# Layer-norm statistics for row groups 1 and 2 moved from the scan prologue into its per-engine plan, with the later groups shifted, and one more `me` buffer in the layers

A Trainium2 kernel in Tile, reviewed for correctness before it was run.

## The reference

~~~python
import numpy as np
import jax
import jax.numpy as jnp
def _softmax(x, axis=-1):
    return jax.nn.softmax(x, axis=axis)
def _gelu(x):
    return jax.nn.gelu(x, approximate=True)
def _silu(x):
    return jax.nn.silu(x)
def _sigmoid(x):
    return jax.nn.sigmoid(x)
def _layernorm(x, axis=-1, eps=1e-5):
    m = jnp.mean(x, axis=axis, keepdims=True)
    v = jnp.var(x, axis=axis, keepdims=True)
    return (x - m) / jnp.sqrt(v + eps)
def _scatter_add(tgt, idx, src, axis=0):
    return tgt.at[idx].add(src)
def _segment_sum(src, seg, n):
    return jax.ops.segment_sum(src, seg, n)
kernel_name = 'mk_adj_preln_d4_adj_256_5be0ea'
def setup_inputs(seed: int = 0):
    np.random.seed(seed)
    _w = jnp.asarray
    def _rec_inputs():
        import jax
        import jax.numpy as jnp
        _gk = jax.random.key(seed)
        x = -0.000929 + 1 * jax.random.normal(jax.random.fold_in(_gk, 1), (4096, 256), jnp.float32)
        _a = jax.random.bernoulli(jax.random.fold_in(_gk, 2), 0.000976562, (4096, 4096))
        _a = jnp.logical_or(_a, jnp.swapaxes(_a, -1, -2))
        _a = jnp.logical_or(_a, jnp.eye(4096, dtype=bool))
        adj = _a.astype(jnp.int32)
        return x, adj
    x, adj = _rec_inputs()
    def _L0_gnn_setup():
        import jax, jax.numpy as jnp
        import numpy as np
        N, IN_DIM, OUT_DIM, HEADS = (4096, 256, 256, 4)
        HEAD_DIM = OUT_DIM // HEADS
        key = jax.random.key(seed)
        k1, k2, k3, k4 = jax.random.split(key, 4)
        h = jax.random.normal(k1, (N, IN_DIM), dtype=jnp.float32)
        adj = jax.random.randint(k2, (N, N), 0, 2).astype(jnp.int32)
        idx = jnp.arange(N)
        adj = adj.at[idx, idx].set(1)
        W = jax.random.normal(k3, (IN_DIM, OUT_DIM), dtype=jnp.float32) / np.sqrt(IN_DIM).astype(np.float32)
        a = jax.random.normal(k4, (HEADS, 2 * HEAD_DIM), dtype=jnp.float32) * 0.1
        return {'h': h, 'adj': adj, 'W': W, 'a': a}
    _L0_gnn_all = _L0_gnn_setup()
    _L0_gnn_in = {k: v for k, v in _L0_gnn_all.items() if k in ('W', 'a', )}
    del _L0_gnn_all
    def _L1_gnn_setup():
        import jax, jax.numpy as jnp
        import numpy as np
        NEG_INF = -9000000000000000.0
        key = jax.random.key(seed)
        k1, k2, k3, k4 = jax.random.split(key, 4)
        N, F = (8192, 256)
        node = jax.random.normal(k1, (N, F), dtype=jnp.float32)
        adj = jax.random.randint(k2, (N, N), 0, 2, dtype=jnp.int32)
        W = jax.random.normal(k3, (F, F), dtype=jnp.float32) * (1.0 / np.sqrt(F))
        a = jax.random.normal(k4, (2 * F, 1), dtype=jnp.float32) * (1.0 / np.sqrt(F))
        return {'node': node, 'adj': adj, 'W': W, 'a': a}
    _L1_gnn_all = _L1_gnn_setup()
    _L1_gnn_in = {k: v for k, v in _L1_gnn_all.items() if k in ('W', 'a', )}
    del _L1_gnn_all
    def _L2_gnn_setup():
        import jax, jax.numpy as jnp
        import numpy as np
        IN_FEATURES = 256
        OUT_FEATURES = 256
        HEADS = 4
        F_HEAD = OUT_FEATURES // HEADS
        N = 4096
        key = jax.random.key(seed)
        k_adj, k_in, k_w, k_phi = jax.random.split(key, 4)
        adj = jax.random.randint(k_adj, (N, N), 0, 2, dtype=jnp.int32)
        x = jax.random.normal(k_in, (N, IN_FEATURES), dtype=jnp.float32)
        lim_w = float(np.sqrt(6.0 / (IN_FEATURES + F_HEAD)))
        weights = jax.random.uniform(k_w, (HEADS, IN_FEATURES, F_HEAD), jnp.float32, -lim_w, lim_w)
        biases = jnp.zeros((HEADS, F_HEAD), jnp.float32)
        lim_p = float(np.sqrt(6.0 / (2 * F_HEAD + 1)))
        phis = jax.random.uniform(k_phi, (HEADS, 2 * F_HEAD, 1), jnp.float32, -lim_p, lim_p)
        return {'adj': adj, 'input': x, 'weights': weights, 'biases': biases, 'phis': phis}
    _L2_gnn_all = _L2_gnn_setup()
    _L2_gnn_in = {k: v for k, v in _L2_gnn_all.items() if k in ('weights', 'biases', 'phis', )}
    del _L2_gnn_all
    def _L3_gnn_setup():
        import jax, jax.numpy as jnp
        import numpy as np
        NHEAD = 4
        HEAD_DIM = 64
        def _split_heads(t):
            N = t.shape[0]
            return t.reshape(N, NHEAD, HEAD_DIM).transpose(1, 0, 2)
        key = jax.random.key(seed)
        ks = jax.random.split(key, 8)
        N, D = (8192, 256)
        s = 1.0 / np.sqrt(D)
        return {'x': jax.random.normal(ks[0], (N, D), dtype=jnp.float32), 'edge': jax.random.randint(ks[1], (N, N), 0, 2, dtype=jnp.int32), 'Wq': jax.random.normal(ks[2], (D, D), dtype=jnp.float32) * s, 'bq': jax.random.normal(ks[3], (D,), dtype=jnp.float32) * 0.01, 'Wk': jax.random.normal(ks[4], (D, D), dtype=jnp.float32) * s, 'bk': jax.random.normal(ks[5], (D,), dtype=jnp.float32) * 0.01, 'Wv': jax.random.normal(ks[6], (D, D), dtype=jnp.float32) * s, 'bv': jax.random.normal(ks[7], (D,), dtype=jnp.float32) * 0.01}
    _L3_gnn_all = _L3_gnn_setup()
    _L3_gnn_in = {k: v for k, v in _L3_gnn_all.items() if k in ('Wq', 'bq', 'Wk', 'bk', 'Wv', 'bv', )}
    del _L3_gnn_all
    return {
        "x": x,
        "adj": adj,
        "L0_gnn_W": _L0_gnn_in["W"],
        "L0_gnn_a": _L0_gnn_in["a"],
        "L1_gnn_W": _L1_gnn_in["W"],
        "L1_gnn_a": _L1_gnn_in["a"],
        "L2_gnn_weights": _L2_gnn_in["weights"],
        "L2_gnn_biases": _L2_gnn_in["biases"],
        "L2_gnn_phis": _L2_gnn_in["phis"],
        "L3_gnn_Wq": _L3_gnn_in["Wq"],
        "L3_gnn_bq": _L3_gnn_in["bq"],
        "L3_gnn_Wk": _L3_gnn_in["Wk"],
        "L3_gnn_bk": _L3_gnn_in["bk"],
        "L3_gnn_Wv": _L3_gnn_in["Wv"],
        "L3_gnn_bv": _L3_gnn_in["bv"],
    }
def reference(x, adj, L0_gnn_W, L0_gnn_a, L1_gnn_W, L1_gnn_a, L2_gnn_weights, L2_gnn_biases, L2_gnn_phis, L3_gnn_Wq, L3_gnn_bq, L3_gnn_Wk, L3_gnn_bk, L3_gnn_Wv, L3_gnn_bv):
    import jax
    import jax.numpy as jnp
    def _L0_gnn_ref(h, adj, W, a):
        import jax, jax.numpy as jnp
        import numpy as np
        N, IN_DIM, OUT_DIM, HEADS = (4096, 256, 256, 4)
        HEAD_DIM = OUT_DIM // HEADS
        n = h.shape[0]
        heads, two_d = a.shape
        d = two_d // 2
        Wh = (h @ W).reshape(n, heads, d)
        s_i = jnp.einsum('nhd,hd->nh', Wh, a[:, :d])
        s_j = jnp.einsum('nhd,hd->nh', Wh, a[:, d:])
        e = s_i[:, None, :] + s_j[None, :, :]
        e = jax.nn.leaky_relu(e, negative_slope=0.2)
        e = jnp.where((adj == 0)[:, :, None], -jnp.inf, e)
        alpha = jax.nn.softmax(e, axis=1)
        out = jnp.einsum('ijh,jhd->ihd', alpha, Wh).reshape(n, heads * d)
        return jax.nn.elu(out)
    def _L1_gnn_ref(node, adj, W, a):
        import jax, jax.numpy as jnp
        import numpy as np
        NEG_INF = -9000000000000000.0
        h = node @ W
        Fdim = W.shape[0]
        s1 = h @ a[:Fdim, 0]
        s2 = h @ a[Fdim:, 0]
        e = jax.nn.leaky_relu(s1[:, None] + s2[None, :], negative_slope=0.01)
        e = jnp.where(adj > 0, e, jnp.float32(NEG_INF))
        att = jax.nn.softmax(e, axis=1)
        return h + att @ node
    def _L2_gnn_ref(adj, input, weights, biases, phis):
        import jax, jax.numpy as jnp
        import numpy as np
        IN_FEATURES = 256
        OUT_FEATURES = 256
        HEADS = 4
        F_HEAD = OUT_FEATURES // HEADS
        N = 4096
        x_prime = jnp.einsum('nd,hdf->hnf', input, weights) + biases[:, None, :]
        phi_src = phis[:, :F_HEAD, 0]
        phi_dst = phis[:, F_HEAD:, 0]
        s_src = jnp.einsum('hnf,hf->hn', x_prime, phi_src)
        s_dst = jnp.einsum('hnf,hf->hn', x_prime, phi_dst)
        S = s_src[:, :, None] + s_dst[:, None, :]
        S = jax.nn.leaky_relu(S, negative_slope=0.2)
        mask = adj.astype(jnp.float32) + jnp.eye(N, dtype=jnp.float32) > 0
        S_masked = jnp.where(mask[None, :, :], S, jnp.float32(-1000000000.0))
        attention = jax.nn.softmax(S_masked, axis=-1)
        h = jnp.einsum('hij,hjf->hif', attention, x_prime)
        h_concat = jnp.transpose(h, (1, 0, 2)).reshape(N, HEADS * F_HEAD)
        return h_concat
    def _L3_gnn_ref(x, edge, Wq, bq, Wk, bk, Wv, bv):
        import jax, jax.numpy as jnp
        import numpy as np
        NHEAD = 4
        HEAD_DIM = 64
        def _split_heads(t):
            N = t.shape[0]
            return t.reshape(N, NHEAD, HEAD_DIM).transpose(1, 0, 2)
        q = _split_heads(x @ Wq + bq)
        k = _split_heads(x @ Wk + bk)
        v = _split_heads(x @ Wv + bv)
        mask = (edge.T.astype(jnp.float32) - 1.0) * 10000.0
        scores = jnp.einsum('hnd,hmd->hnm', q, k) / np.sqrt(HEAD_DIM)
        scores = scores + mask[None, :, :]
        attn = jax.nn.softmax(scores, axis=-1)
        ctx = jnp.einsum('hnm,hmd->hnd', attn, v)
        return ctx.transpose(1, 0, 2).reshape(x.shape[0], NHEAD * HEAD_DIM)
    h = jnp.maximum(_layernorm(x, axis=-1), 0.0)
    x = x + _L0_gnn_ref(h, adj, L0_gnn_W, L0_gnn_a)
    h = jnp.maximum(_layernorm(x, axis=-1), 0.0)
    x = x + _L1_gnn_ref(h, adj, L1_gnn_W, L1_gnn_a)
    h = jnp.maximum(_layernorm(x, axis=-1), 0.0)
    x = x + _L2_gnn_ref(adj, h, L2_gnn_weights, L2_gnn_biases, L2_gnn_phis)
    h = jnp.maximum(_layernorm(x, axis=-1), 0.0)
    x = x + _L3_gnn_ref(h, adj, L3_gnn_Wq, L3_gnn_bq, L3_gnn_Wk, L3_gnn_bk, L3_gnn_Wv, L3_gnn_bv)
    return x
_drawn_inputs = setup_inputs
def setup_inputs(seed=0):
    import zlib
    import numpy as np
    out = dict(_drawn_inputs(seed))
    spreads = {'L2_gnn_biases': (0.0, 0.1)}
    factors = {'L3_gnn_bq': 64.0, 'L3_gnn_bk': 64.0, 'L3_gnn_bv': 8.0}
    for name, (base, spread) in spreads.items():
        noise = np.random.default_rng([zlib.crc32(name.encode()), seed]).standard_normal(out[name].shape)
        drawn = base * np.exp(spread * noise) if base else spread * noise
        out[name] = jnp.asarray(drawn.astype(out[name].dtype))
    for name, factor in factors.items():
        out[name] = (out[name] * factor).astype(out[name].dtype)
    return out
~~~

## The kernel before

This version passed the check below.

Parts that the change does not touch are left out, as marked.

~~~python
from contextlib import ExitStack
import concourse.bass as bass
import concourse.tile as tile
from concourse import mybir
from concourse.bass import ts
from concourse.masks import make_identity
from concourse._compat import with_exitstack
F32 = mybir.dt.float32
F16 = mybir.dt.float16
BF16 = mybir.dt.bfloat16
I32 = mybir.dt.int32
AF = mybir.ActivationFunctionType
ALU = mybir.AluOpType
AX = mybir.AxisListType
PSUM = bass.MemoryType.PSUM
DRAM = bass.MemoryType.DRAM
P = 128
D = 256
KC = D // P
IB = 512
SUB = IB // P
JG = 4
EPS = 1e-5
NEG = -(2.0**100)
TO_L3 = 1e4 * 2.0**-100
LAG = 3
U32 = mybir.dt.uint32
F8 = mybir.dt.float8e4
CH = 256
TOPK = 24
CAPS = [
# ... lines 32 to 34 left out
KEPT = 15
MORE = CAPS[0] - KEPT
MARK = 8192.0
FAR = -1e30
W = 264
WL = W + TOPK
ORDER = [b for k in range(16) for b in (k, 31 - k)]
LATE = [
# ... lines 43 to 45 left out
RING = 36 * 512
AT_ONCE = 8
EARLY = 6
OWN = 2 * D + 12
ROW = OWN + TOPK + 4
RAW = 8
AHEAD = 4
BOUND = 4900.0
class Sparse:
# ... lines 55 to 59 left out
    def run(self, w0, a0, w1, a1, w2, b2, phi2, wq, bq, wk, bk, wv, bv):
        tc, nc = self.tc, self.nc
        with ExitStack() as ctx:
            const = self.const = ctx.enter_context(tc.tile_pool(name="s_const", bufs=1))
            self.dram = ctx.enter_context(tc.tile_pool(name="s_dram", bufs=1, space=DRAM))
            self.work = ctx.enter_context(tc.tile_pool(name="s_work", bufs=1))
            nc.scalar.preload_act_table_set("natural_log_exp_and_others")
            E = mybir.EngineType
# ... lines 68 to 71 left out
    def constants(self):
        nc, const = self.nc, self.const
        self.ident = const.tile([P, P], F32, name="s_ident")
        make_identity(nc, self.ident)
        self.ident_bf = const.tile([P, P], BF16, name="s_ident_bf")
        nc.vector.tensor_copy(self.ident_bf, self.ident)
        self.mark = const.tile([P, P], BF16, name="s_mark")
        nc.vector.tensor_scalar(self.mark, self.ident, MARK, None, ALU.mult)
        self.below = const.tile([P, P], BF16, name="s_below")
        ones = self.ones = const.tile([P, P], BF16, name="s_ones")
# ... lines 82 to 87 left out
        self.eps = const.tile([P, 1], F32, name="s_eps")
        nc.vector.memset(self.eps, EPS)
        self.over = self.const.tile([P, 1], F32, name="s_over_mark")
        nc.vector.memset(self.over, -MARK)
        self.none = self.const.tile([P, 1], F32, name="s_none_n")
        nc.vector.memset(self.none, float(n))
    def load_w(self, name, w):
        w_sb = self.const.tile([P, KC, D], F32, name=f"s_w_{name}")
# ... lines 96 to 104 left out
    def extended(self, name, w, a, H, bias=None):
        nc, const = self.nc, self.const
        per = D // H
        we = const.tile([P, KC, W], F32, name=f"s_we_{name}")
# ... lines 109 to 117 left out
        ab = self.work.tile([P, 2, H, per], F32, name=f"s_a_{name}", tag="ab", bufs=2)
# ... lines 119 to 124 left out
        if bias is not None:
            be = const.tile([P, W], F32, name=f"s_be_{name}")
# ... lines 127 to 131 left out
        for i, r in enumerate(rows):
            if i and H == 4:
                yield
            for k, at in ((1, D), (0, D + H)):
                pr = self.work.tile([P, H, per], F32, name=f"s_wa_{name}_{i}_{k}", tag="wa")
# ... lines 137 to 141 left out
    def weights(self):
        nc, const = self.nc, self.const
        w1, a1, w2, b2, phi2, wq, bq, wk, bk, wv, bv = self.given
        second = self.extended("l1", w1, a1, 1)
        next(second)
        yield
        third = self.extended("l2", w2, phi2, 4, bias=b2)
        next(third)
        self.we1, _ = next(second)
        yield
        for made in third:
# ... lines 153 to 155 left out
        self.wkv = const.tile([P, KC, 2 * D], F32, name="s_wkv")
        nc.sync.dma_start(out=self.wkv[:, :, 0:D], in_=wk.rearrange("(c p) f -> p c f", p=P))
        nc.sync.dma_start(out=self.wkv[:, :, D:], in_=wv.rearrange("(c p) f -> p c f", p=P))
        self.bqkv = const.tile([P, 3 * D], F32, name="s_bqkv")
# ... lines 160 to 165 left out
    def tables(self):
        nc = self.nc
        self.tab = []
        for l in range(3):
            t = self.dram.tile([self.n + 1, WL if l == 1 else W], F32, name=f"s_tab{l}")
            self.tab.append(t)
        self.tab.append(self.dram.tile([self.n + 1, 2 * D], F32, name="s_tab3"))
        self.placed = self.dram.tile([self.n, ROW], F32, name="s_placed")
        raw = lambda name: self.pool.tile([P, self.n // 4], F32, name=name, tag="raw", bufs=RAW)
# ... lines 175 to 184 left out
    def lists(self, w0, a0):
        tc, nc, nt, n = self.tc, self.nc, self.nt, self.n
        self.ok = self.const.tile([P, 8], F32, name="s_ok")
        nc.vector.memset(self.ok, 1.0)
        with ExitStack() as ctx:
            self.pool = ctx.enter_context(tc.tile_pool(name="s_scan", bufs=2))
            self.pacc = ctx.enter_context(tc.tile_pool(name="s_macc", bufs=4, space=PSUM))
            self.pp = ctx.enter_context(tc.tile_pool(name="s_mp", bufs=3, space=PSUM))
            self.pe = ctx.enter_context(tc.tile_pool(name="s_me", bufs=1, space=PSUM))
            self.top = self.pool.tile([P, nt, TOPK], F32, name="s_top", bufs=1)
            self.sums = self.pool.tile([P, nt, 4], F32, name="s_sums", bufs=1)
            self.keep = self.pool.tile([P, nt, ROW], F32, name="s_keep", bufs=1)
            self.ids = self.keep[:, :, OWN:].bitcast(U32)
            self.scan(w0, a0)
    def scan(self, w0, a0):
        nc, nt, n = self.nc, self.nt, self.n
        halves, groups = 2 * nt, nt // 4
        raw, low = {}, {}
        state = {"load": 0, "cast": 0}
        def load(upto):
            while state["load"] < min(upto, 4 * nt):
                q = state["load"]
                raw[q] = self.pool.tile([P, n // 4], I32, name=f"s_raw_{q}", tag="raw", bufs=RAW)
# ... lines 208 to 211 left out
        def cast(upto):
            while state["cast"] < min(upto, 4 * nt):
                q = state["cast"]
                r, h = divmod(q, 4)
                if h == 0:
                    low[r] = self.pool.tile([P, n], F8, name=f"s_low_{r}", tag="low", bufs=5)
# ... lines 218 to 220 left out
                )
                state["cast"] += 1
        self.ident = self.const.tile([P, P], F32, name="s_ident")
        make_identity(nc, self.ident)
        self.eps = self.const.tile([P, 1], F32, name="s_eps")
        nc.vector.memset(self.eps, EPS)
        self.over = self.const.tile([P, 1], F32, name="s_over_mark")
        nc.vector.memset(self.over, -MARK)
        self.none = self.const.tile([P, 1], F32, name="s_none_n")
        nc.vector.memset(self.none, float(n))
        xl = lambda g: self.keep[:, 4 * g : 4 * (g + 1), 0:D]
        bring = lambda g: nc.sync.dma_start(
            out=xl(g),
            in_=self.x_in[4 * g * P : 4 * (g + 1) * P, :].rearrange("(t p) d -> p t d", p=P),
        )
        norms, scale = {}, {}
        def stats(g, k):
            if k == 0:
                norms[g] = self.norms_of(self.pool, xl(g), 4, f"t{g}")
            next(norms[g])
        def scaled(g):
            scale[g] = next(norms[g])
        bring(0)
        first = self.extended("l0", w0, a0, 4)
        next(first)
        self.tables()
        load(4)
# ... lines 248 to 251 left out
        for g in range(3):
            for k in range(4):
                stats(g, k)
            next(norms[g])
            scaled(g)
            cast(2 * g + 2)
            if g == 0:
                *_, (self.we0, _) = first
        later = self.weights()
        next(later)
        todo = {e: {} for e in ("act", "pe", "dve", "pool")}
        def plan(engine, at, *work):
            todo[engine].setdefault(at, []).extend(work)
        def run(engine, at):
            for work in todo[engine].pop(at, ()):
                work()
        def table(u):
            rn = scale[u // 2]
            h = self.pool.tile([P, 2, D], F32, name=f"s_h_t{u}", tag="h", bufs=2)
# ... lines 271 to 277 left out
            pt = self.pp.tile([P, IB], F32, tag="ps", name=f"s_pt_t{u}")
# ... lines 279 to 282 left out
            ht = self.pool.tile([P, 2, KC, P], F32, name=f"s_ht_t{u}", tag="ht", bufs=2)
            nc.scalar.copy(ht, pt.rearrange("p (k c r) -> p k c r", k=2, c=KC))
            yield
            ps = [self.times(ht[:, k], self.we0, W, f"t0_{2 * u + k}") for k in range(2)]
            yield
            for k in range(2):
                nc.scalar.copy(self.keep[:, 2 * u + k, D : D + W], ps[k])
            yield
        for u in range(2 * groups):
            stages = table(u)
            step = lambda stages=stages: next(stages)
            for engine, after in (("act", 0), ("pe", 1), ("act", 2), ("pe", 4), ("act", 5)):
                plan(engine, 2 * u + after, step)
        for g in range(3, groups):
            begin = 4 * (g - 3)
            for k in range(4):
                plan("dve", begin + k, lambda g=g, k=k: stats(g, k))
            plan("act", begin + 6, lambda g=g: next(norms[g]))
            plan("dve", begin + 8, lambda g=g: scaled(g))
        for r in range(nt):
            plan("act", 8 * (r + 1) + 2, lambda r=r: self.number(r))
        whole, last = [], 0
        for j in range(nt // 2):
            begin = max(4 * (10 + j), 16 * (j + 1) + 3)
            stages = self.early(j)
            step = lambda stages=stages: next(stages)
            plan("pool", begin, step)
            last = max(last + 13 if j else begin + 24, begin + 17)
            plan("dve", last, step)
            for k in range(3):
                plan("dve", last + 2 + k, step)
            for k in range(EARLY + 1):
                plan("pe", last + 6 + 2 * k, step)
            plan("act", last + 2 * EARLY + 8, step)
            whole.append(last + 2 * EARLY + 8)
        counted = 4 * (halves - 7)
        sorting = self.sort()
        plan("pe", counted, lambda: next(sorting))
        plan("dve", counted + 1, lambda: next(sorting))
        placed = 0
        end = max(whole)
        for at in range(end + 1):
            t, s = divmod(at, 4)
            r, half = divmod(t, 2)
            if s == 0:
                g = t - 3
                if 0 <= g < groups:
                    nc.sync.dma_start(
                        out=self.tab[0][4 * g * P : 4 * (g + 1) * P, :].rearrange(
# ... lines 332 to 334 left out
                    )
                if t + 3 < groups:
                    bring(t + 3)
                if 2 <= t < 7:
                    next(later, None)
            if s in (0, 2):
                load(state["cast"] + RAW)
                cast(2 * t + 4 + min(10, max(0, t - 8)) + s // 2 + 1)
            run("act", at)
            run("pe", at)
            if t < halves:
                if s == 0 and half == 0:
                    cand = self.pool.tile(
# ... lines 348 to 350 left out
                if s == 3 and half == 1:
                    self.merge(r, cand)
            run("dve", at)
            run("pool", at)
            if t > halves - 6 and not nt // 2 * 16 <= at < nt // 2 * 16 + 4:
# ... lines 356 to 363 left out
    def constants(self):
        nc, const, pool = self.nc, self.const, self.pool
        nt, n = self.nt, self.n
        self.ident_bf = const.tile([P, P], BF16, name="s_ident_bf")
        nc.vector.tensor_copy(self.ident_bf, self.ident)
        self.mark = const.tile([P, P], BF16, name="s_mark")
        nc.vector.tensor_scalar(self.mark, self.ident, MARK, None, ALU.mult)
        G = n // IB
        of = [self.ident[:, k : k + 1] for k in range(3)]
        either = pool.tile([P, 2], F32, name="s_either", bufs=1)
        nc.vector.tensor_tensor(either[:, 0:1], of[0], of[1], ALU.add)
        nc.vector.tensor_scalar(either[:, 1:2], of[1], float(CH), None, ALU.mult)
        place = pool.tile([P, 2, CH], F32, name="s_place", bufs=1)
# ... lines 377 to 380 left out
        places = self.places = const.tile([P, IB], BF16, name="s_places")
# ... lines 382 to 385 left out
        tall = pool.tile([P, G], F32, name="s_tall", bufs=1)
# ... lines 387 to 390 left out
        short = pool.tile([P, G], F32, name="s_short", bufs=1)
        nc.vector.tensor_scalar(short, tall, of[2], either[:, 0:1], ALU.mult, ALU.add)
        stands = self.stands = const.tile([P, G, P], BF16, name="s_stands")
        nc.vector.tensor_copy(stands, short.unsqueeze(2).to_broadcast([P, G, P]))
        nc.gpsimd.memset(self.ids, n)
        own = pool.tile([P, nt], F32, name="s_own", bufs=1)
# ... lines 397 to 401 left out
        self.below = const.tile([P, P], BF16, name="s_below")
        ones = self.ones = const.tile([P, P], BF16, name="s_ones")
# ... lines 404 to 409 left out
    def marks(self, r, g, lo, cand):
        nc = self.nc
        pt = self.pacc.tile([P, IB], F32, tag="acc", name=f"s_pt_{r}_{g}")
# ... lines 413 to 428 left out
    def number(self, r):
        nc, n = self.nc, self.n
        a = self.pool.tile([P, TOPK - 1], F32, name=f"s_ids_{r}", tag="ids")
# ... lines 432 to 435 left out
    def early(self, j):
        nc, pool = self.nc, self.pool
        E, H = EARLY, 4
        two = self.keep[:, 2 * j : 2 * j + 2, :]
        g = pool.tile([P, 2, E, W], F32, name=f"s_g_{j}", tag="g", bufs=3)
# ... lines 441 to 447 left out
        e = pool.tile([P, 2, E + 1, H], F32, name=f"s_ee_{j}", tag="ee", bufs=2)
# ... lines 449 to 459 left out
        p = self.pe.tile([P, 2, E + 1, H], F32, name=f"s_pe_{j}", tag="p", bufs=1)
# ... lines 461 to 463 left out
        me = pool.tile([P, 2, D], F32, name=f"s_mee_{j}", tag="mee", bufs=2)
        nc.vector.tensor_tensor(
            me.rearrange("p u (h d) -> p u h d", h=H),
            two[:, :, D : 2 * D].rearrange("p u (h d) -> p u h d", h=H),
            p[:, :, E, :].unsqueeze(3).to_broadcast([P, 2, H, D // H]), ALU.mult,
# ... lines 469 to 476 left out
        acc = self.pp.tile([P, IB], F32, name=f"s_ae_{j}", tag="ps")
        acc = acc.rearrange("p (u d) -> p u d", u=2)
        nc.tensor.matmul(acc, lhsT=self.ident, rhs=me, start=True, stop=False)
        yield
        for k in range(E):
# ... lines 482 to 487 left out
    def norms_of(self, pool, x, m, name):
        nc = self.nc
        mv = pool.tile([P, m, 2], F32, name=f"s_mv_{name}", tag=f"mv{m}", bufs=2)
        for k in range(m):
            st = pool.tile([P, 6], F32, name=f"s_st_{name}_{k}", tag="st", bufs=3)
# ... lines 493 to 496 left out
        y = pool.tile([P, 3, m], F32, name=f"s_y_{name}", tag=f"y{m}", bufs=2)
# ... lines 498 to 503 left out
        rn = pool.tile([P, 2 * m], F32, name=f"s_rn_{name}", tag=f"rn{m}", bufs=2)
# ... lines 505 to 511 left out
    def sort(self):
        nc, nt = self.nc, self.nt
        lst = self.pool
        wide = lambda name: lst.tile([P, self.n // 4], F32, name=name, tag="raw", bufs=RAW)
        edges = self.edges = lst.tile([P, nt], F32, name="s_edges", bufs=1)
        nc.vector.tensor_reduce(edges, self.sums, AX.X, ALU.add)
        deg = lst.tile([P, nt], F32, name="s_deg", bufs=1)
        nc.vector.tensor_scalar(deg, edges, -1.0, float(TOPK), ALU.add, ALU.min)
        nc.vector.tensor_scalar(deg, deg, 0.0, None, ALU.max)
        Q = TOPK + 1
        num = lst.tile([P, Q], F32, name="s_num", bufs=1)
# ... lines 523 to 528 left out
        hot = lst.tile([P, Q, nt], BF16, name="s_hot", bufs=1)
# ... lines 530 to 535 left out
        total = [self.pp.tile([P, IB], F32, tag="ps", name=f"s_total{a}") for a, _ in parts]
        rank = [self.pacc.tile([P, IB], F32, tag="acc", name=f"s_rank{a}") for a, _ in parts]
# ... lines 538 to 554 left out
        posf = lst.tile([P, nt], F32, name="s_posf", bufs=1)
        nc.vector.tensor_reduce(posf, place.rearrange("p (q t) -> p t q", q=Q), AX.X, ALU.add)
        self.pos = lst.tile([P, nt], U32, name="s_pos", bufs=1)
# ... lines 558 to 560 left out
    def to_place(self, t):
# ... lines 562 to 567 left out
        tc.add_manual_dep(
# ... lines 569 to 575 left out
    def checks(self):
        nc, nt, ok, top, lst = self.nc, self.nt, self.ok, self.top, self.pool
        lim = lst.tile([P, TOPK], F32, name="s_lim", bufs=1)
# ... lines 579 to 582 left out
        over = lst.tile([P, TOPK], F32, name="s_over", bufs=1)
        nc.vector.tensor_tensor(over, self.ran[:, 0:TOPK, nt - 1], lim, ALU.is_le)
        nc.vector.tensor_reduce(ok[:, 3:4], over, AX.X, ALU.min)
        some = lst.tile([P, self.n // 4], F32, name="s_some", tag="raw", bufs=RAW)
        some = some[:, : nt * TOPK].rearrange("p (t k) -> p t k", t=nt)
        nc.vector.tensor_scalar(some, top, MARK, None, ALU.is_gt)
        have = lst.tile([P, nt], F32, name="s_have", bufs=1)
# ... lines 590 to 596 left out
    def reload(self):
# ... lines 598 to 600 left out
        near = self.near = self.big.tile([P, nt, 32], U32, name="s_near")
        for a, b in ((0, 2), (nt - 2, nt), (2, nt - 2)):
# ... lines 603 to 606 left out
            if a == 0:
                for i in self.sent:
                    tc.add_manual_dep(
# ... lines 610 to 617 left out
        self.own_f = self.big.tile([P, nt], F32, name="s_own_f")
        nc.vector.tensor_copy(self.own_f, near[:, :, TOPK])
        where = self.big.tile([P, nt], F32, name="s_place_of")
# ... lines 621 to 625 left out
        self.away = self.big.tile([P, nt, TOPK], F32, name="s_away")
# ... lines 627 to 630 left out
    def share_place(self):
        nc, big, work, n = self.nc, self.big, self.work, self.n
        near = self.near[:, 0, KEPT : CAPS[0]]
        some = work.tile([P, MORE], BF16, name="s_some_more")
        nc.vector.tensor_scalar(some, near, float(n), None, ALU.is_lt)
        ps = self.pp.tile([P, IB], F32, tag="ps", name="s_ps_more")
# ... lines 637 to 642 left out
        of = work.tile([P, MORE + 4], F32, name="s_of_more")
# ... lines 644 to 653 left out
        many = work.tile([P, 1], F32, name="s_many_more")
        nc.vector.tensor_reduce(many, some, AX.X, ALU.add)
        i = work.tile([P, P], F32, name="s_i_more")
# ... lines 657 to 660 left out
        own = work.tile([P, 1], F32, name="s_p_more")
# ... lines 662 to 665 left out
        num = work.tile([P, MORE], F32, name="s_num_more")
# ... lines 667 to 671 left out
        past = work.tile([P, P], F32, name="s_past_more")
        nc.vector.tensor_scalar(past, i, 0.0, None, ALU.is_ge)
        self.to_edge = big.tile([P, P], F32, name="s_to_edge")
        nc.vector.scalar_tensor_tensor(self.to_edge, i, many, past, ALU.is_lt, ALU.mult)
        pt = self.pp.tile([P, IB], F32, tag="ps", name="s_pt_more")
        nc.tensor.transpose(pt[:, 0:P], self.to_edge, self.ident)
        self.to_row = big.tile([P, P], F32, name="s_to_row")
        nc.scalar.copy(self.to_row, pt[:, 0:P])
        pe = self.pp.tile([P, IB], F32, tag="ps", name="s_pe_more")
        nc.tensor.matmul(pe[:, : MORE + 4], lhsT=self.to_edge, rhs=of, start=True, stop=True)
        edge = self.edge = big.tile([P, MORE + 4], F32, name="s_edge")
# ... lines 683 to 685 left out
        self.which = big.tile([P, MORE], F32, name="s_which")
        nc.vector.tensor_scalar(self.which, num, own, valid, ALU.is_equal, ALU.mult)
        self.half = big.tile([P, MORE], F32, name="s_half")
        nc.vector.tensor_scalar(self.half, self.which, 0.5, None, ALU.mult)
        nc.vector.tensor_tensor(edge[:, 0:MORE], edge[:, 0:MORE], self.which, ALU.mult)
        self.none = big.tile([P, 1], F32, name="s_none_more")
        nc.vector.tensor_scalar(self.none, valid, -1.0, 1.0, ALU.mult, ALU.add)
        row = work.tile([P, 1], F32, name="s_row_more")
        nc.vector.tensor_reduce(row, edge[:, 0:MORE], AX.X, ALU.add)
        self.far = big.tile([P, 1], U32, name="s_far_more")
        nc.vector.scalar_tensor_tensor(self.far, self.none, float(n), row, ALU.mult, ALU.add)
    def more_scores(self, l, mine, ge, e):
        nc, pool, H = self.nc, self.pool, 1 if l == 1 else 4
        ps = self.pp.tile([P, IB], F32, tag="ps", name=f"s_ps_src_{l}")
        s = pool.tile([P, 4], F32, name=f"s_s_more_{l}", tag="s_more", bufs=1)[:, 0:H]
# ... lines 701 to 712 left out
        if l == 1:
            eq = pool.tile([P, TOPK - 1], F32, name="s_eq_more", tag="eq_more", bufs=1)
# ... lines 715 to 721 left out
        to = pool.tile([P, MORE, 4], F32, name=f"s_to_{l}", tag="to", bufs=1)[:, :, 0:H]
# ... lines 723 to 726 left out
        back = self.pp.tile([P, IB], F32, tag="ps", name=f"s_back_{l}")
# ... lines 728 to 733 left out
    def more_rows(self, l, p, ge):
        nc, pool, H = self.nc, self.pool, 1 if l == 1 else 4
        v0 = 0 if l < 3 else D
        own = pool.tile([P, MORE, 4], F32, name=f"s_pm_{l}", tag="pm", bufs=1)[:, :, 0:H]
        nc.scalar.copy(own, p[:, KEPT : CAPS[0], :])
        ps = self.pp.tile([P, IB], F32, tag="ps", name=f"s_ps_more_{l}")
# ... lines 740 to 742 left out
        to = pool.tile([P, MORE, 4], F32, name=f"s_by_{l}", tag="to", bufs=1)[:, :, 0:H]
# ... lines 744 to 746 left out
        s = pool.tile([P, 4], F32, name=f"s_by_more_{l}", tag="s_more", bufs=1)[:, 0:H]
# ... lines 748 to 751 left out
    def normed(self, pool, xt, name, into=None):
# ... lines 753 to 757 left out
        if h is None:
            h = pool.tile([P, D], F32, name=f"s_h_{name}", tag="h", bufs=2)
        self.nc.scalar.activation(h, xt, AF.Relu, bias=rn[:, 1:2], scale=rn[:, 0:1])
        yield h
    def turned(self, pool, h, name):
        nc = self.nc
        ht = pool.tile([P, KC, P], F32, name=f"s_ht_{name}", tag="ht", bufs=3)
        pt = self.pp.tile([P, IB], F32, tag="ps", name=f"s_pht_{name}")
# ... lines 766 to 770 left out
    def times(self, ht, w, width, name):
        ps = self.pp.tile([P, IB], F32, tag="ps", name=f"s_ps_{name}")
# ... lines 773 to 793 left out
    def layers(self):
        tc, nc, nt = self.tc, self.nc, self.nt
        with ExitStack() as ctx:
            big = self.big = ctx.enter_context(tc.tile_pool(name="s_big", bufs=1))
            self.pacc = ctx.enter_context(tc.tile_pool(name="s_pacc", bufs=4, space=PSUM))
            shares = ctx.enter_context(tc.tile_pool(name="s_pe", bufs=1, space=PSUM))
            self.pp = ctx.enter_context(tc.tile_pool(name="s_pp", bufs=3, space=PSUM))
            self.turns = 0
            self.shares = shares.tile([P, IB], F32, name="s_shares")
            rx = self.all = big.tile([P, nt, D + WL], F32, name="s_rx")
# ... lines 804 to 808 left out
            self.ring = big.tile([P, RING], F32, name="s_ring")
            self.eself = big.tile([P, nt, 4], F32, name="s_eself")
            self.norms = big.tile([P, 2, nt], F32, name="s_norms")
            self.both = big.tile([P, nt + 1], F32, name="s_both")
            with tc.manual_schedule():
                self.reload()
                with tc.tile_pool(name="s_late", bufs=2) as self.pool:
                    self.late()
                self.pool = ctx.enter_context(tc.tile_pool(name="s_main", bufs=2))
# ... lines 818 to 822 left out
    def late(self):
# ... lines 824 to 859 left out
        def scores(i):
# ... lines 861 to 863 left out
            e = pool.tile([P, 2 * 9 * H], F32, name=f"s_e_0_{i}", tag="e0", bufs=3)
# ... lines 865 to 875 left out
            top = pool.tile([P, 2, H], F32, name=f"s_m_0_{i}", tag="m0", bufs=3)[:, :m, :]
# ... lines 877 to 884 left out
        def weigh(i):
            m, K = size(i)
            early, before = part(i, D, 2 * D), part(i, OWN - H, OWN)
            tot = pool.tile([P, 2, H], F32, name=f"s_t_0_{i}", tag="t0", bufs=3)[:, :m, :]
            me = pool.tile([P, 2, D], F32, name=f"s_me_0_{i}", tag="me0", bufs=4)[:, :m, :]
# ... lines 890 to 892 left out
            else:
                p = exps.pop(i)
                by_head = p.rearrange("p n k h -> p n h k")
                was = pool.tile([P, 2, H], F32, name=f"s_was_{i}", tag="was", bufs=2)[:, :m, :]
# ... lines 897 to 911 left out
            acc = self.pacc.tile([P, 2, D], F32, tag="acc", name=f"s_acc_0_{i}")[:, :m, :]
# ... lines 913 to 928 left out
        def settle(i):
            m, _ = size(i)
            xt, acc = part(i, 0, D), sums.pop(i)
            ex = pool.tile([P, 2, D], F32, name=f"s_ex_{i}", tag="ex", bufs=2)[:, :m, :]
# ... lines 933 to 949 left out
            pt = self.pp.tile([P, IB], F32, tag="ps", name=f"s_pht_0_{i}")
# ... lines 951 to 954 left out
            ht = pool.tile([P, 2, KC, P], F32, name=f"s_ht_0_{i}", tag="ht0", bufs=2)
# ... lines 956 to 961 left out
            for u in range(m):
                nc.vector.tensor_tensor(xt[:, u, :], xt[:, u, :], ps[u][:, 0:D], ALU.add)
                nc.scalar.copy(part(i, 2 * D, D + W)[:, u, :], ps[u][:, D:W])
            nc.scalar.copy(part(i, D + W, D + WL), self.near[:, first : first + m, 0:TOPK])
            for b in LATE[i]:
                if pending:
# ... lines 968 to 973 left out
        def go_on(i):
            if 0 <= i < len(LATE):
                if i not in steps:
                    steps[i] = settle(i)
                next(steps[i])
        for i in range(len(LATE) + 3):
            fill(i)
# ... lines 981 to 992 left out
    def layer(self, l):
# ... lines 994 to 999 left out
        def fill(i):
            nonlocal at
            while todo and nt - len(todo) <= i + AHEAD:
                j = todo[0]
                K = self.slots(l, j)
# ... lines 1005 to 1012 left out
                if l == 3:
                    vs[j] = self.pool.tile([P, D], F32, name=f"s_vself_{j}", tag="vself", bufs=5)
# ... lines 1015 to 1023 left out
        def settle(c, parts=(0, 1)):
            if 0 in parts and c in sums:
                behind[c] = self.settle(l, c, sums.pop(c), made)
                next(behind[c])
            if 1 in parts and c in behind:
                next(behind[c])
        def norm(d):
            if l < 3 and d in behind:
                turning[d] = self.turned(self.pool, next(behind.pop(d)), f"{l + 1}_{d}")
                next(turning[d])
        def product(d):
            if d in turning:
                rows[d] = self.advance(l + 1, d, next(turning.pop(d)), made)
                next(rows[d])
        def third(d):
            if d in rows:
                next(rows.pop(d), None)
            for send in made:
                self.send(*send)
            made.clear()
        S, N = (0, 1) if l == 1 else (1, 2)
# ... lines 1045 to 1065 left out
    def scores(self, l, b, mine, g):
        nc, pool = self.nc, self.pool
        H = 1 if l == 1 else 4
        G = self.slots(l, b)
        K = CAPS[b]
        more = b == 0
        e = pool.tile([P, TOPK, H], F32, name=f"s_e_{l}_{b}", tag="e", bufs=3)
# ... lines 1073 to 1106 left out
        top = pool.tile([P, H], F32, name=f"s_m_{l}_{b}", tag="m", bufs=3)
# ... lines 1108 to 1111 left out
        if l == 1:
            p = pool.tile([P, TOPK, H], F32, name=f"s_p_{l}_{b}", tag="p", bufs=2)
# ... lines 1114 to 1117 left out
    def mutual(self, b, g):
        nc, pool = self.nc, self.pool
        K = self.slots(1, b)
        eq = pool.tile([P, CAPS[0], TOPK - 1], BF16, name=f"s_eq_{b}", tag="eq", bufs=1)
# ... lines 1122 to 1124 left out
        has = pool.tile([P, CAPS[0]], F32, name=f"s_has_{b}", tag="has", bufs=1)
# ... lines 1126 to 1130 left out
    def weigh(self, l, b, me, g, p):
        nc, pool = self.nc, self.pool
        H = 1 if l == 1 else 4
        G = self.slots(l, b)
        K = CAPS[b]
        more = b == 0
        tot = pool.tile([P, H], F32, name=f"s_t_{l}_{b}", tag="t", bufs=3)
# ... lines 1138 to 1144 left out
        both = self.pacc.tile([P, 2, D], F32, tag="acc", name=f"s_acc_{l}_{b}")
        acc = both[:, 0, :]
        self.turns += 1
        if l == 1:
            if more:
                rows = self.more_rows(l, p, g[:, KEPT + 1, :])
                by_edge = self.pp.tile([P, IB], F32, tag="ps", name="s_by_edge")[:, 0:D]
                nc.tensor.matmul(by_edge, lhsT=self.to_row, rhs=rows, start=True, stop=True)
            nc.vector.tensor_scalar(acc, me, p[:, K, :], None, ALU.mult)
            for k in range(G):
                nc.vector.scalar_tensor_tensor(
# ... lines 1156 to 1162 left out
        if full:
            mev = pool.tile([P, D], F32, name=f"s_me_{l}_{b}", tag="me", bufs=3)
            nc.vector.tensor_scalar(mine, mine, 0.5, None, ALU.mult)
        else:
            mev = g[:, G, v0 : v0 + D]
        nc.vector.tensor_tensor(
            mev.rearrange("p (h d) -> p h d", h=H), me.rearrange("p (h d) -> p h d", h=H),
            mine.unsqueeze(2).to_broadcast([P, H, D // H]), ALU.mult,
        )
        if full:
            nc.tensor.matmul(
                both, lhsT=self.ident, rhs=mev.unsqueeze(1).to_broadcast([P, 2, D]),
                start=True, stop=False,
            )
# ... lines 1177 to 1194 left out
    def settle(self, l, b, acc, made):
# ... lines 1196 to 1198 left out
        if l == 3:
            y = pool.tile([P, D], F32, name=f"s_out_{b}", tag="out", bufs=3)
# ... lines 1201 to 1208 left out
    def advance(self, l, b, ht, made):
# ... lines 1210 to 1218 left out
        else:
# ... lines 1220 to 1222 left out
            kv = pool.tile([P, 2 * D], F32, name=f"s_kv_{b}", tag="kv", bufs=3)
# ... lines 1224 to 1228 left out
            qk = pool.tile([P, 4, 64], F32, name=f"s_qk_{b}", tag="qk", bufs=2)
# ... lines 1230 to 1234 left out
            for k, v in ((0, q), (1, kv[:, 0:D])):
                junk = pool.tile([P, D], F32, name=f"s_sq_{b}_{k}", tag="sq", bufs=1)
                nc.scalar.activation(
                    junk, v, AF.Square, accum_out=self.norms[:, k, b : b + 1]
                )
    def verdict(self):
# ... lines 1241 to 1243 left out
        nm = pool.tile([P, 2], F32, name="s_nm")
        nc.vector.tensor_reduce(nm, self.norms, AX.X, ALU.max)
        low = pool.tile([P, 1], F32, name="s_okmin")
        nc.vector.tensor_reduce(low, ok, AX.X, ALU.min)
        tr = self.pp.tile([P, IB], F32, tag="ps", name="s_tr")
        for k, v in enumerate((nm[:, 0:1], nm[:, 1:2], low)):
            nc.tensor.transpose(tr[0:1, ts(k, P)], v, self.ident)
        r = pool.tile([1, 4], F32, name="s_r")
# ... lines 1252 to 1258 left out
        bad = pool.tile([1, 1], I32, name="s_bad")
        nc.vector.tensor_scalar(bad, r[:, 0:1], -1.0, 1.0, ALU.mult, ALU.add)
        return nc.values_load(bad[0:1, 0:1], min_val=0, max_val=1)
class Net:
    def __init__(self, ctx, tc, x, adj, out):
# ... lines 1264 to 1268 left out
        const = ctx.enter_context(tc.tile_pool(name="const", bufs=1))
        self.const = const
        self.big = ctx.enter_context(tc.tile_pool(name="big", bufs=1))
        self.dram = ctx.enter_context(tc.tile_pool(name="dram", bufs=1, space=DRAM))
        self.pacc = ctx.enter_context(tc.tile_pool(name="pacc", bufs=4, space=PSUM))
        self.pp = ctx.enter_context(tc.tile_pool(name="pp", bufs=4, space=PSUM))
        self.ident = const.tile([P, P], F32, name="ident")
        make_identity(nc, self.ident)
        self.ident_bf = const.tile([P, P], BF16, name="ident_bf")
        nc.vector.tensor_copy(self.ident_bf, self.ident)
        self.ident_h = const.tile([P, P], F16, name="ident_h")
        nc.vector.tensor_copy(self.ident_h, self.ident)
        self.off_diag = const.tile([P, P], BF16, name="off_diag")
        nc.vector.tensor_scalar(self.off_diag, self.ident, -1.0, 1.0, ALU.mult, ALU.add)
        self.sel = const.tile([8, 8, P], F32, name="sel")
# ... lines 1284 to 1286 left out
        self.x = self.big.tile([P, self.nt, D], F32, name="x_sb")
# ... lines 1288 to 1292 left out
        self.mask = self.dram.tile([self.n, self.n], BF16, name="mask_d")
        self.mask_t = self.dram.tile([self.n, self.n], BF16, name="mask_t_d")
        self.load_masks(adj)
    def psum(self, name):
        return self.pp.tile([P, IB], F32, tag="ps", name=name)
    def load_masks(self, adj):
        nc, tc = self.nc, self.tc
        per = 8
        with tc.tile_pool(name="mload", bufs=2) as pool:
            for b in range(self.nb):
                cols = pool.tile([P, self.nt, IB], BF16, name=f"mcols_{b}", tag="mcols")
                for s in range(SUB):
                    it = b * SUB + s
                    raw = pool.tile([P, self.n], I32, name=f"adj_{it}", tag="adj")
                    nc.sync.dma_start(out=raw, in_=adj[ts(it, P), :])
                    row = pool.tile([P, self.n], BF16, name=f"mrow_{it}", tag="mrow")
                    nc.vector.tensor_scalar(row, raw, 0.0, NEG, ALU.is_equal, ALU.mult)
                    nc.sync.dma_start(out=self.mask[ts(it, P), :], in_=row)
                    for j0 in range(0, self.nt, per):
                        k = min(per, self.nt - j0)
                        pt = self.pp.tile([P, per, P], BF16, tag="ps", name=f"mt_{it}_{j0}")
# ... lines 1314 to 1322 left out
    def norm_stats(self, pool, name):
        nc, nt = self.nc, self.nt
        mv = pool.tile([P, nt, 2], F32, name=f"mv_{name}")
        for t in range(nt):
            st = pool.tile([P, 6], F32, name=f"st_{name}_{t}", tag="st", bufs=4)
            nc.vector.bn_stats(st, self.x[:, t, :])
            nc.vector.bn_aggr(mv[:, t, :], st)
        std = pool.tile([P, nt], F32, name=f"std_{name}")
        nc.vector.tensor_scalar(std, mv[:, :, 1], EPS, None, ALU.add)
        nc.scalar.activation(std, std, AF.Sqrt)
        rstd = pool.tile([P, nt], F32, name=f"rstd_{name}")
        nc.vector.reciprocal(rstd, std)
        nmr = pool.tile([P, nt], F32, name=f"nmr_{name}")
        nc.vector.scalar_tensor_tensor(nmr, mv[:, :, 0], -1.0, rstd, ALU.mult, ALU.mult)
        return rstd, nmr
    def h_chunk(self, pool, rstd, nmr, g, name, into=None):
        nc = self.nc
        hs = []
        for s in range(SUB):
            t = g * SUB + s
            if into is None:
                h = pool.tile([P, D], F32, name=f"h_{name}_{t}", tag="h", bufs=2 * SUB)
# ... lines 1345 to 1350 left out
        ht = pool.tile([P, KC, IB], F32, name=f"ht_{name}_{g}", tag="ht", bufs=2)
# ... lines 1352 to 1365 left out
    def rows(self, pool, cols, b, k, name):
# ... lines 1367 to 1370 left out
        r = pool.tile([8, IB], F32, name=f"row_{name}_{b}", tag="rows", bufs=2)
# ... lines 1372 to 1377 left out
    def finish(self, pool, acc, b, name, elu=False, store=False):
        nc = self.nc
        tr = []
        for h in range(4):
            a = pool.tile([65, IB], F32, name=f"fa_{name}_{b}_{h}", tag="fa", bufs=4)
            nc.scalar.copy(a, acc[h][:65, :])
            tr.append(a)
        for s in range(SUB):
# ... lines 1386 to 1390 left out
            rec = pool.tile([P, 4], F32, name=f"rec_{name}_{t}", tag="rec", bufs=2)
            nc.vector.reciprocal(rec, pv[:, :, 64])
            o = pool.tile([P, 4, 64], F32, name=f"o_{name}_{t}", tag="o", bufs=2)
# ... lines 1394 to 1398 left out
            if elu:
                e = pool.tile([P, D], F32, name=f"e_{name}_{t}", tag="e", bufs=2)
# ... lines 1401 to 1411 left out
    def graph_attention(self, name, w, a, heads, slope, bias=None, elu=False, loops=False):
        nc, tc, nt, n = self.nc, self.tc, self.nt, self.n
        H = heads
        per = D // H
        with ExitStack() as ctx:
            keep = ctx.enter_context(tc.tile_pool(name=f"keep_{name}", bufs=1))
            vals = self.big.tile([P, nt, 260], F32, tag="vals", name=f"vals_{name}")
            src = keep.tile([P, nt, H], F32, name=f"src_{name}")
            dst = keep.tile([P, nt, H], F32, name=f"dst_{name}")
            top = keep.tile([P, nt, H], F32, name=f"top_{name}")
# ... lines 1422 to 1426 left out
            with tc.tile_pool(name=f"max_{name}", bufs=1) as mp:
                drow = mp.tile([P, H, n], F32, name=f"drow_{name}")
                with tc.tile_pool(name=f"prep_{name}", bufs=1) as pool:
                    w_sb = pool.tile([P, KC, D], F32, name=f"w_{name}")
# ... lines 1431 to 1438 left out
                    a_sb = pool.tile([P, 2, H, per], F32, name=f"a_{name}")
# ... lines 1440 to 1443 left out
                    if bias is not None:
                        b_sb = pool.tile([P, 4, 64], F32, name=f"b_{name}")
                        nc.sync.dma_start(out=b_sb, in_=bias.partition_broadcast(P))
                    rstd, nmr = self.norm_stats(pool, name)
                    for g in range(self.nb):
# ... lines 1449 to 1451 left out
                        for s in range(SUB):
# ... lines 1453 to 1461 left out
                            else:
                                wt = pool.tile([P, D], F32, name=f"wt_{name}_{t}", tag="wt", bufs=3)
# ... lines 1464 to 1468 left out
                            for k, to in ((0, src), (1, dst)):
                                pr = pool.tile(
# ... lines 1471 to 1477 left out
                for t in range(nt):
                    m = mp.tile([P, n], BF16, name=f"m_{name}_{t}", tag="m", bufs=2)
# ... lines 1480 to 1484 left out
                    for h in range(H):
                        junk = mp.tile([P, n], BF16, name=f"junk_{name}_{t}_{h}", tag="junk")
# ... lines 1487 to 1490 left out
            z = keep.tile([P, nt, H], F32, name=f"z_{name}")
            nc.vector.tensor_tensor(z, src, top, ALU.add)
            nc.vector.scalar_tensor_tensor(z, z, slope, z, ALU.mult, ALU.max)
            ab = keep.tile([P, nt, 2 * H], F32, name=f"ab_{name}")
# ... lines 1495 to 1498 left out
            dst_hi = keep.tile([P, nt, H], F32, name=f"dst_hi_{name}")
            nc.vector.tensor_scalar(dst_hi, dst, 1.0 - slope, None, ALU.mult)
            dst_lo = keep.tile([P, nt, H], F32, name=f"dst_lo_{name}")
            nc.vector.tensor_scalar(dst_lo, dst, slope, None, ALU.mult)
            pool = ctx.enter_context(tc.tile_pool(name=f"main_{name}", bufs=1))
            for b in range(self.nb):
                r = self.rows(pool, ab, b, 2 * H, f"ab{name}")
                abb = []
                for h in range(H):
                    u = pool.tile([P, 2, IB], F32, name=f"abb_{name}_{b}_{h}", tag="abb", bufs=2 * H)
# ... lines 1509 to 1511 left out
                acc = [
                    self.pacc.tile([P, IB], F32, tag="acc", name=f"acc_{name}_{b}_{k}")
                    for k in range(4)
                ]
                for j0 in range(0, nt, JG):
                    m = pool.tile([P, JG, IB], BF16, name=f"mt_{name}_{b}_{j0}", tag="mt", bufs=3)
# ... lines 1518 to 1523 left out
                    for j in range(j0, j0 + JG):
# ... lines 1525 to 1528 left out
                        e = pool.tile([P, H, IB], F32, name=f"e_{name}_{b}_{j}", tag="sc", bufs=3)
# ... lines 1530 to 1537 left out
                        for h in range(H):
                            p = pool.tile([P, IB], F32, name=f"p_{name}_{b}_{j}_{h}", tag="p", bufs=4)
# ... lines 1540 to 1554 left out
                else:
                    for s in range(SUB):
                        t = b * SUB + s
                        rec = pool.tile([P, 1], F32, name=f"rec_{name}_{t}", tag="rec", bufs=2)
# ... lines 1559 to 1563 left out
    def dot_attention(self, wq, bq, wk, bk, wv, bv):
        nc, tc, nt, n, nb = self.nc, self.tc, self.nt, self.n, self.nb
        scale = 1.0 / 8.0
        with ExitStack() as ctx:
            keep = ctx.enter_context(tc.tile_pool(name="keep_l3", bufs=1))
            vals = self.big.tile([P, nt, 260], F32, tag="vals", name="vals_l3")
            v4 = vals.rearrange("p t (h d) -> p t h d", h=4)
            nc.gpsimd.memset(v4[:, :, :, 64:65], 1.0)
            qt = keep.tile([P, KC, n], F32, name="qt")
            kt = keep.tile([P, KC, n], F32, name="kt")
            neg_max = keep.tile([P, nt, 4], F32, name="neg_max")
            with tc.tile_pool(name="prep_l3", bufs=1) as pool:
                ws = []
                for k, w in (("q", wq), ("k", wk), ("v", wv)):
                    w_sb = pool.tile([P, KC, D], F32, name=f"w{k}_sb")
                    nc.sync.dma_start(out=w_sb, in_=w.rearrange("(c p) f -> p c f", p=P))
                    ws.append(w_sb)
                qk_bias = pool.tile([P, 2, KC], F32, name="qk_bias")
# ... lines 1582 to 1584 left out
                bv_sb = pool.tile([P, 4, 64], F32, name="bv_sb")
# ... lines 1586 to 1609 left out
            alone = [keep.tile([P, 4, IB], F32, name=f"alone_{k}") for k in range(2)]
# ... lines 1611 to 1620 left out
            with tc.tile_pool(name="max_l3", bufs=2) as pool:
                tops = pool.tile([P, nt * 4, nb], F32, name="tops", bufs=1)
                for t in range(nt):
                    raw = pool.tile([P, n], BF16, name=f"m_l3_{t}", tag="m")
                    nc.sync.dma_start(out=raw, in_=self.mask_t[ts(t, P), :])
                    m = pool.tile([P, n], F16, name=f"mh_l3_{t}", tag="mh")
# ... lines 1627 to 1629 left out
                    for h in range(4):
                        for g in range(nb):
# ... lines 1632 to 1636 left out
                            junk = pool.tile([P, IB], F16, name=f"junk_l3_{t}_{h}_{g}", tag="junk")
# ... lines 1638 to 1645 left out
            pool = ctx.enter_context(tc.tile_pool(name="main_l3", bufs=1))
            for b in range(nb):
                q = heads_of(b)
                r = self.rows(pool, neg_max, b, 4, "nm")
                nmb = pool.tile([P, 4, IB], F32, name=f"nmb_{b}", tag="nmb")
                for h in range(4):
                    self.spread(nmb[:, h, :], r, 4, h, f"pnm_{b}_{h}")
                acc = [
                    self.pacc.tile([P, IB], F32, tag="acc", name=f"acc_l3_{b}_{k}")
# ... lines 1655 to 1663 left out
                for j0 in range(0, nt, JG):
                    raw = pool.tile([P, JG, IB], BF16, name=f"mt_l3_{b}_{j0}", tag="mt", bufs=2)
# ... lines 1666 to 1671 left out
                    m = pool.tile([P, JG, IB], F16, name=f"mth_l3_{b}_{j0}", tag="mth", bufs=2)
                    nc.vector.tensor_scalar(m, raw, TO_L3, None, ALU.mult)
                    for j in range(j0, j0 + JG):
                        for h in range(4):
# ... lines 1676 to 1683 left out
                            e = pool.tile([P, IB], F32, name=f"e_l3_{b}_{j}_{h}", tag="sc", bufs=3)
                            nc.vector.tensor_tensor(e, ps, nmb[:, h, :], ALU.add)
                            p = pool.tile([P, IB], F32, name=f"p_l3_{b}_{j}_{h}", tag="p", bufs=LAG + 2)
# ... lines 1687 to 1710 left out
_INS = [
# ... lines 1712 to 1715 left out
def kernel(**inputs):
# ... lines 1717 to 1723 left out
    for name in _INS:
        a = _np.ascontiguousarray(inputs[name])
        arrays[f"in_{name}_dram"] = a
        args.append(
            nc.dram_tensor(
# ... lines 1729 to 1731 left out
    args.append(
        nc.dram_tensor(
# ... lines 1734 to 1741 left out
~~~

## The change

The scan should start its mark and merge work sooner, so only group 0's layer-norm statistics and the first two casts stay ahead of the main loop. Groups 1 and 2 join the per-engine plan at the first steps, timed so that each scale is ready when `table(u)` first uses it, and groups from 3 on start two steps later. In the layers, the `me` tile gets a fourth buffer so that the vector engine can run further ahead of the accumulating matmuls.

~~~diff
--- before.py
+++ after.py
@@ -248,16 +248,14 @@
         bring(1)
         load(RAW - 2)
         bring(2)
         self.constants()
-        for g in range(3):
-            for k in range(4):
-                stats(g, k)
-            next(norms[g])
-            scaled(g)
-            cast(2 * g + 2)
-            if g == 0:
-                *_, (self.we0, _) = first
+        for k in range(4):
+            stats(0, k)
+        next(norms[0])
+        scaled(0)
+        cast(2)
+        *_, (self.we0, _) = first
         later = self.weights()
         next(later)
         todo = {e: {} for e in ("act", "pe", "dve", "pool")}
         def plan(engine, at, *work):
@@ -292,14 +290,15 @@
             stages = table(u)
             step = lambda stages=stages: next(stages)
             for engine, after in (("act", 0), ("pe", 1), ("act", 2), ("pe", 4), ("act", 5)):
                 plan(engine, 2 * u + after, step)
-        for g in range(3, groups):
-            begin = 4 * (g - 3)
+        for g in range(1, groups):
+            begin = 0 if g == 1 else 2 if g == 2 else 4 * (g - 3) + 2
+            slow = g > 2
             for k in range(4):
-                plan("dve", begin + k, lambda g=g, k=k: stats(g, k))
-            plan("act", begin + 6, lambda g=g: next(norms[g]))
-            plan("dve", begin + 8, lambda g=g: scaled(g))
+                plan("dve", begin + k * (g > 1), lambda g=g, k=k: stats(g, k))
+            plan("act", begin + (6 if slow else 4 if g == 2 else 1), lambda g=g: next(norms[g]))
+            plan("dve", begin + (8 if slow else 5 if g == 2 else 2), lambda g=g: scaled(g))
         for r in range(nt):
             plan("act", 8 * (r + 1) + 2, lambda r=r: self.number(r))
         whole, last = [], 0
         for j in range(nt // 2):
@@ -1160,9 +1159,9 @@
             return acc
         v0 = 0 if l < 3 else D
         full = G % 2 == 0
         if full:
-            mev = pool.tile([P, D], F32, name=f"s_me_{l}_{b}", tag="me", bufs=3)
+            mev = pool.tile([P, D], F32, name=f"s_me_{l}_{b}", tag="me", bufs=4)
             nc.vector.tensor_scalar(mine, mine, 0.5, None, ALU.mult)
         else:
             mev = g[:, G, v0 : v0 + D]
         nc.vector.tensor_tensor(
~~~

## The check

The check is the build for the chip, then a run in the instruction-level simulator with its race detector on. The run must end, and the outputs must be finite and agree with the reference within bounds. The ways it can end:

A. it passes
B. a data race: two accesses to the same memory (SBUF, PSUM or DRAM) that nothing orders, a PSUM bank conflict among them
C. a semaphore race: a wait that different increments can meet, or an increment or clear that is not ordered with a wait and can change what the wait sees
D. deadlock or hang: instructions wait on each other for ever, whether the build finds the cycle, the simulator stops, or the run times out
E. NaN or inf turns up in an output or on the way
F. wrong values: finite, but they differ from the reference by more than the check allows
G. a read of memory that was never written or still holds another tile's data, or an access out of bounds
H. the build refuses the kernel: no space, an operand or instruction that the hardware rules do not allow, or a check of the builder such as low-precision accumulation
I. the chip stops the program with an error

## The review, before the run

**Producer before consumer in the plan.** Each step runs act, then pe, marks and merge, then dve, then pool.
- `table(u)` reads `scale[u // 2]` at act 2u, so `scale[g]` is needed at act 4g.
- Group 1: stats at dve 0, `next` at act 1, `scaled` at dve 2, needed at act 4. Safe.
- Group 2: stats at dve 2 to 5, act 6, `scaled` at dve 7, needed at act 8. Safe.
- Group g > 2: stats at dve 4g-10 to 4g-7, act 4g-4, `scaled` at dve 4g-2, needed at act 4g. Safe.
- Every generator still gets six `next` calls in the right order.

**Input rows.** `bring(1)` and `bring(2)` precede the loop. `bring(3)` is at step 0 and `bring(4)` at step 4. The first statistics of groups 3 and 4 are at dve 2 and 6, so no row is read before it is brought.

**Raw and low tiles.**
- The prologue loads six quarters and now casts two.
- At step 0, `load(2 + 8)` reaches quarter 9. Quarters 8 and 9 can reuse the slots of 0 and 1, already cast. `cast(5)` follows.
- At step 2, `load(13)` needs casts up to 4, which are done.
- Marks at step `at` need about quarter `at // 2`, and the casts stay ahead. `low` holds at most five rows, as many as its five buffers. Safe.

**`rn`, `y` and `st` slots.**
- `rn` has two buffers. `rn[2]` at dve 7 follows table 1 at act 2, `rn[3]` at dve 10 follows table 3 at act 6, and `rn[4]` at dve 14 follows table 5 at act 10. Safe.
- `y` starts at act 1, 6, 8 and 12. Each reused slot was finished by an earlier `scaled`. Safe.
- `st` lives only inside one statistics step and has three buffers.

**`mv4` slots, the least trusted place.** The tile is `tag=f"mv{m}", bufs=2`. It is first written in a group's first statistics step. It should be last read in `scaled`, which forms the mean-times-rstd bias from it.
- Before the change, group g lived from 4(g-3) to 4(g-3)+8. At dve 8, `scaled(3)` was planned ahead of `stats(5, 0)`, so two slots were exactly enough.
- Now group 1 ends at dve 2, where `scaled(1)` is listed before `stats(2, 0)` and `stats(3, 0)`. Groups 2 and 3 then hold both slots.
- Group 2 holds its slot until `scaled(2)` at dve 7, and group 3 until dve 10.
- Group 4 has `begin = 4 * (4 - 3) + 2 = 6`, so `stats(4, 0)` is emitted at dve 6 and needs a third `mv4`.
- The slot it waits for is freed only by vector instructions emitted one step later, at dve 7.

If vector instructions keep program order, the group 4 write waits on an instruction behind it in the same stream. The build then finds a slot deadlock. If the scheduler may move ready work, `scaled(2)` overtakes the blocked write and nothing breaks.

`layers` visibly uses `with tc.manual_schedule():`. The lines of `run` that call `lists` are not shown. They follow `E = mybir.EngineType`, which suggests a list of engines held in order, and the per-engine plan in `scan` is written as if order were fixed.

**Later groups.** Group 5 starts at dve 10, where `scaled(3)` is listed first. The pattern is tight but correct from there on.

**Extra `me` buffer.** It costs 1 KiB per partition in `s_main`. `s_rx` takes 69,632 bytes and `s_ring` 73,728. The Trainium skill's SBUF page gives about 208 KiB usable per partition. The remaining pools leave little room, so lack of space is possible, but no shown line settles it. More buffers cannot create a slot cycle there.

**Races, PSUM, numerics.** No PSUM tile, matmul flag, DRAM range or manual dependency changes. The arithmetic of the statistics is the same. Tile derives the waits between the accesses to the pool tiles that the moved work touches, so this reordered emission alone makes no race, and no uninitialised read either while every producer is still emitted before its consumer.

Chances: A 0.34, B 0.01, C 0.01, D 0.54, E 0.01, F 0.01, G 0.01, H 0.06, I 0.01

Forecast: D.

## The result

The version deadlocked.

~~~text
DeadlockException: Deadlock detected!
Tile s_mv_t4_364 (needed by I-367, InstBNStatsAggregate from kernel.py::493) is waiting for a slot of tag 'mv4' of pool 's_scan' (bufs=2); all of that tag's slots are held by s_mv_t2_273, s_mv_t3_277.
Tile s_raw_17_513 (needed by I-514, InstDMACopy from kernel.py::208) is waiting for a slot of tag 'raw' of pool 's_scan' (bufs=8); all of that tag's slots are held by s_raw_10_251, s_raw_11_253, s_raw_12_255, s_raw_13_298, s_raw_14_341, s_raw_15_415, s_raw_16_459, s_raw_9_208.
If the tiles on a line above must be live at the same time, raise bufs= for their tag or give some of them another tag.
  line 1736, in kernel: with _tile.TileContext(nc) as tc:
~~~

## Why

**The fault.** Three groups need an `mv4` tile at once, and the tag has two slots. The tile is `mv = pool.tile([P, m, 2], F32, name=f"s_mv_{name}", tag=f"mv{m}", bufs=2)`, with m = 4 for every group of the scan.

The changed plan gives these vector steps:

| Group | `begin` | Statistics at dve | `scaled` at dve |
|---|---|---|---|
| 2 | 2 | 2 to 5 | 7 (`begin + 5`) |
| 3 | 2 | 2 to 5 | 10 (`begin + 8`) |
| 4 | 6 | 6 to 9 | 14 |

**Code order.** At dve 2, `scaled(1)` is listed first. `stats(2, 0)` and `stats(3, 0)` follow, and from there `s_mv_t2` and `s_mv_t3` hold both slots. At dve 6, `stats(4, 0)` emits the first write of `s_mv_t4`, which is the waiting I-367. Only at dve 7 comes `scaled(2)`, the last `next` on group 2's generator.

The body of that last stage is left out. Group 2's earlier stages, up to act 6, all precede dve 6, and the tool still shows `s_mv_t2` as held. Its last use must therefore lie in `scaled(2)`. So I-367 waits for a release that depends on a later vector instruction, and that instruction does not pass I-367. The printed lines do not show where the order is fixed. The deadlock does show that `scaled(2)` was not moved ahead.

**The `raw` line is a consequence.** From the `load` and `cast` counts, quarter 8 is cast at step 8, quarter 9 at step 10, and quarter 17 is loaded at step 12. `s_raw_16` has a slot, so quarter 8's cast got through although it is emitted after dve 6. Quarter 9's cast did not, and `s_raw_17` waits behind it.

This fits casts on the scalar engine. At step 8 the cast is emitted before `run("act", 8)`, which starts `table(4)`. That table takes `rn = scale[u // 2]`, group 2's scale, which `scaled(2)` never delivers. The cast's engine is in lines left out, so this link is an inference.

**Why the version before passed.** Groups 0 to 2 finished in the prologue. From group 3 on, groups started four steps apart and ended eight after their start. At dve 8, for instance, `scaled(3)` was listed ahead of `stats(5, 0)`, so two slots were enough. The change put group 2 into the loop and started it together with group 3, which made a third overlap at dve 6.

**Repair.** None is shown. A small one, not run, is to plan group 2's `scaled` at `begin + 4`, by writing `4 if g == 2` in place of `5 if g == 2` in the last `plan("dve", ...)`. It then falls on dve 6. The loop over g plans group 2 before group 4, so it is emitted ahead of `stats(4, 0)`. It still follows the `next(norms[2])` of act 6, because act runs before dve in a step.

The other repair, also not run, is `bufs=3` for the `mv` tag. The overlap peaks at three: groups 2, 3 and 4 at dve 6, and two again once `scaled(2)` runs at dve 7. By this count either should remove the cycle rather than hide it. Raising `raw` would leave I-367 stuck.

**Unrelated.** The `me` tile's `bufs=4` belongs to the layers, while both lines of the message name pool `s_scan`.

**Not settled.** Whether the version so repaired builds, fits in SBUF with the fourth `me` buffer, and gives right values.

## On a chip

The build stops, so no program reaches a chip. If a program with this order and this wait were built, the vector engine would wait for ever, since the Trainium skill's page on PSUM says that the VectorE queue is strict FIFO.

## The review in hindsight

The forecast was right, and so was the cause. The deciding step was to write down each group's life in vector steps and compare it with the slots of its tag: "Group 4 has `begin = 4 * (4 - 3) + 2 = 6`, so `stats(4, 0)` is emitted at dve 6 and needs a third `mv4`." It then placed the release one step later, at dve 7, in the same stream.

One point was left conditional: "If vector instructions keep program order". The result answers it, since the scheduler did not move `scaled(2)` forward. The printed lines do not show where that order is fixed.

The review found the `raw` tiles safe on their own counts. That agrees with reading the tool's second line as a result of the first.

## What to carry to other kernels

When work moves from a prologue into a step-by-step plan, list for each rotating tag the step of the first write and the step of the last use, read or write, of every tile. Count how many are live at each step, with the order inside a step. If the count exceeds `bufs` and the release comes from a later instruction of the same engine, the build deadlocks wherever that engine's instructions keep the order in which they are written. When a deadlock message names several tags, look first for the one whose release lies behind its own waiter; another line may only follow from it.
